# A change to a kernel

A Trainium2 kernel in raw Bass. Each change is traced through the code before it is run; then its result is given, and at the end why.

## The inputs

From the reference program:

~~~python
kernel_name = 'mk_gnn_resnorm_d4_gnn_r16_9bc49c'
~~~

The reference program's inputs, by name, type and shape:

~~~text
x: float32 [3125, 128]
src: int32 [50000]
dst: int32 [50000]
edge_attr_128: float32 [50000, 128]
edge_weight: float32 [50000]
L0_gnn_W1: float32 [128, 128]
L0_gnn_b1: float32 [128]
L0_gnn_W2: float32 [128, 128]
L0_gnn_b2: float32 [128]
L0_gnn_W3: float32 [128, 128]
L0_gnn_b3: float32 [128]
L1_gnn_weight_l: float32 [128, 128]
L1_gnn_weight_r: float32 [128, 128]
L1_gnn_att: float32 [1, 4, 32]
L1_gnn_bias: float32 [128]
L2_gnn_W_f: float32 [384, 128]
L2_gnn_b_f: float32 [128]
L2_gnn_W_s: float32 [384, 128]
L2_gnn_b_s: float32 [128]
L3_gnn_conv_W: float32 [10, 128, 128]
L3_gnn_conv_b: float32 [10, 128]
L3_gnn_ln_g: float32 [10, 128]
L3_gnn_ln_b: float32 [10, 128]
L3_gnn_res_W: float32 [128, 128]
L3_gnn_res_b: float32 [128]
L3_gnn_res_g: float32 [128]
L3_gnn_res_beta: float32 [128]
~~~

## The kernel

This version passes the check below. Parts that the changes do not touch are left out, as marked.

~~~python
import numpy as np
import concourse.bass as bass
from concourse import mybir
F32 = mybir.dt.float32
I32 = mybir.dt.int32
BF16 = mybir.dt.bfloat16
F32R = mybir.dt.float32r
ALU = mybir.AluOpType
ACT = mybir.ActivationFunctionType
AX = mybir.AxisListType
N = 3125
E = 50000
# ... lines 13 to 96 left out
        before = c["h_t"][0:ER, 2 * EC:3 * EC].bitcast(I32)
# ... lines 98 to 601 left out
PQ = 4
FILLERS = 6
KP = NU + NS - 1
KP += -KP % 32
NPB = KP // PQ
# ... lines 607 to 620 left out
        self.after = sb("pairs_up_to_tile", [NS - 1, 1])
# ... lines 622 to 1368 left out
def attention(nc, c, d, att, rows, acc, meanwhile):
    from contextlib import ExitStack
    with ExitStack() as ctx:
# ... lines 1372 to 1416 left out
        (s_in, s_ps, s_at, s_fs, s_fr, s_cl, s_oht, s_far, s_oh, s_z, s_lo, s_u, s_s, s_sc, s_T, s_up, s_lt, s_r, s_rc, s_rn, s_bd,
         s_fl, s_dp, s_c, s_cc, s_hf, s_tp, s_d, s_k, s_kk, s_sl, s_x, s_w, s_wc, s_msg, s_A, s_rs, s_O, s_hv) = (c["sems"].take("att_" + n) for n in names)
# ... lines 1419 to 1425 left out
        LATE, AHEAD = NPB + 2 - BEHIND, 2
# ... lines 1427 to 1429 left out
        def _(pool):
            for b in range(NPB):
# ... lines 1432 to 1436 left out
            for b in range(NPB - HOLD, NPB):
                pool.wait_ge(s_g[b % HOLD], 16 * PQ * (b // HOLD + 1))
            for s0, n in GROUPS:
                pool.wait_ge(s_O, min(NU + s0 + n, KP))
# ... lines 1441 to 1443 left out
        def _(sp):
            with nc.allow_non_contiguous_dma(reason="one value to a partition"):
                sp.dma_start(att_c[:, :], att.rearrange("o h f -> (h f) o")).then_inc(s_in, 16)
            for b in range(NPB):
# ... lines 1448 to 1460 left out
            for b in range(NPB - 4, NPB):
# ... lines 1462 to 1465 left out
        def _(pe):
# ... lines 1467 to 1517 left out
            def scatter(b):
                pe.wait_ge(s_msg, b + 1)
                pe.wait_ge(s_oh, b + 1)
                if b >= LATE:
                    pe.wait_ge(s_O, PQ * (b - 1))
                elif b >= 1:
                    pe.wait_ge(s_O, PQ * b)
# ... lines 1525 to 1531 left out
            for i in range(NPB + BEHIND + 1):
# ... lines 1533 to 1536 left out
                if 2 <= i <= NPB + 1:
# ... lines 1538 to 1544 left out
                if 1 <= i < NPB:
                    keep_busy(i - 1)
                if i < NPB:
                    terms(i)
        @block.scalar
        def _(act):
# ... lines 1551 to 1601 left out
            for i in range(NPB + BEHIND):
# ... lines 1603 to 1608 left out
                if 1 <= i <= NPB:
# ... lines 1610 to 1614 left out
                if 0 <= i - BEHIND + AHEAD < NPB:
# ... lines 1616 to 1618 left out
        def _(dve):
# ... lines 1620 to 1692 left out
            def merge(b):
                tile = four(nc, dve, c["pair_tile"], b, NS - 1)
                s = b // PER_SB
                dve.wait_ge(s_A, b + 1)
                carries = b % PER_SB == 0 and b
                if carries:
                    dve.wait_ge(s_sl, s + 1)
                    dve.wait_ge(s_O, PQ * b)
                    for w in range(2):
                        heads = acc[:, w, bass.ds(tile[0], 1), :].rearrange("r o (h f) -> r (o h) f", h=HEADS)
                        vec.tensor_tensor(heads, heads, scale[:, :].unsqueeze(2).to_broadcast([T, HEADS, HW]), ALU.mult).then_inc(s_rs, 1)
                for q in range(PQ):
                    k = b * PQ + q
                    dve.wait_ge(s_O, k - 1) if k >= 2 else dve.wait_ge(s_cl, 1)
                    if carries and q < 2:
                        dve.wait_ge(s_rs, 2 * s)
                    o = acc[:, q % 2, bass.ds(tile[q], 1), :].rearrange("r o f -> r (o f)")
                    vec.tensor_tensor(o, o, sums(b)[0:T, q // 2, (q % 2) * SW:(q % 2 + 1) * SW], ALU.add).then_inc(s_O, 1)
            onehots_t(0)
            for i in range(NPB + BEHIND + 1):
                if BEHIND <= i < NPB + BEHIND:
                    message(i - BEHIND)
                if 1 <= i <= NPB:
# ... lines 1716 to 1720 left out
                if i + 1 < NPB:
# ... lines 1722 to 1726 left out
                if i > BEHIND:
                    merge(i - BEHIND - 1)
# ... lines 1729 to 1745 left out
def bridge_and_gate(nc, c, d, br, acc, rows, ea, w_f, w_s, ly, room):
    from contextlib import ExitStack
    with ExitStack() as ctx:
# ... lines 1749 to 1792 left out
        names = ("weights_loaded", "weights_negated", "sums_cleared", "onehot", "onehot_t", "edge_t", "edge_t_copied",
                 "core_sum", "core_sum_read", "core_abs", "core_exp", "log", "softplus", "gate", "messages", "pair_sums", "node_sums", "columns_summed",
                 "places_copied")
        (s_w, s_wn, s_cl, s_oh, s_oht, s_eT, s_et, s_z, s_zr, s_ab, s_ex, s_ln, s_sp, s_gt, s_msg, s_A, s_O, s_fin, s_pl) = (
# ... lines 1797 to 1809 left out
        def _(pool):
# ... lines 1811 to 1814 left out
            for b in range(NPB):
# ... lines 1816 to 1820 left out
            for b in range(NPB - 4, NPB):
                pool.wait_ge(s_g[b % 4], 16 * PQ * (b // 4 + 1))
        @block.sync
        def _(sp):
# ... lines 1825 to 1841 left out
            for b in range(4, NPB):
# ... lines 1843 to 1846 left out
            for b in range(NPB - 4, NPB):
# ... lines 1848 to 1850 left out
        def _(pe):
# ... lines 1852 to 1913 left out
            def scatter(b):
                pe.wait_ge(s_msg, b + 1)
                if b >= 1:
                    pe.wait_ge(s_O, PQ * b)
# ... lines 1918 to 1938 left out
            for b in range(NPB):
                if b + 2 < NPB:
                    transposes(b + 2)
                if b + 1 < NPB:
# ... lines 1943 to 1945 left out
            scatter(NPB - 1)
        @block.scalar
        def _(act):
# ... lines 1949 to 1969 left out
            def copy_edges(b):
                act.wait_ge(s_eT, b + 1)
                if b >= 2:
                    act.wait_ge(s_z, b - 1)
                nc.scalar.copy(e_t[:, b % 2, :], p_e[:, :]).then_inc(s_et, 1)
            def gate(b):
                act.wait_ge(s_sp, b + 1)
                nc.scalar.activation(gate_of(b), sp_[:, :, 0:D], ACT.Exp, scale=-1.0).then_inc(s_gt, 1)
            act.wait_ge(s_e, 1)
            for i in range(NG_ + 3):
                if there(i):
                    squares(i)
                if there(i - 3) and (i - 3) % 2:
                    store(act, i - 3)
                if there(i):
                    deviation(i)
            for g in range(NG_ + 1):
                if there(g):
                    first_part(g)
                if there(g - 1):
                    second_part(g - 1)
                if g in (3, 4):
                    copy_edges(g - 3)
            for b in range(NPB):
                act.wait_ge(s_zr, b + 1)
                if b >= 1:
                    act.wait_ge(s_ln, b)
                nc.scalar.activation(ab[:, :, :], z[:, b % 2, :, :], ACT.Abs).then_inc(s_ab, 1)
                if b + 2 < NPB:
                    copy_edges(b + 2)
                if b >= 1:
                    gate(b - 1)
                act.wait_ge(s_ab, b + 1)
                nc.scalar.activation(ab[:, :, :], ab[:, :, :], ACT.Exp, scale=-1.0).then_inc(s_ex, 1)
                act.wait_ge(s_ex, b + 1)
                nc.scalar.activation(core_of(b), ab[:, :, :], ACT.Ln, bias=1.0).then_inc(s_ln, 1)
            gate(NPB - 1)
        @block.vector
        def _(dve):
            vec = nc.vector
            vec.memset(eps[:, :], EPS).then_inc(s_e, 1)
            def normed(g):
                s0, n = GROUPS[g]
                a = acc[:, 0, s0:s0 + n, :].rearrange("r s (h f) -> r s h f", h=HEADS)
                vec.tensor_scalar(den[:, g % 2, 0:n, :], a[:, :, :, HF:HW].rearrange("r s h o -> r s (h o)"), 1e-16, None, ALU.max).then_inc(s_sg, 1)
                dve.wait_ge(s_sg, g + 1)
                vec.reciprocal(inv[:, g % 2, 0:n, :], den[:, g % 2, 0:n, :]).then_inc(s_si, 1)
                dve.wait_ge(s_si, g + 1)
                if g >= 2:
                    dve.wait_ge(s_tt, g - 1)
                vec.tensor_tensor(y[:, g % 2, 0:n, :].rearrange("r s (h f) -> r (s h) f", h=HEADS), a[:, :, :, 0:HF].rearrange("r s h f -> r (s h) f"),
                                  inv[:, g % 2, 0:n, :].rearrange("r s h -> r (s h)").unsqueeze(2).to_broadcast([T, n * HEADS, HF]), ALU.mult).then_inc(s_y, 1)
            def added(g):
                s0, n = GROUPS[g]
                dve.wait_ge(s_tt, g + 1)
                if g >= 2:
                    dve.wait_ge(s_c, g - 1)
                vec.scalar_tensor_tensor(t[:, g % 2, 0:n * T].rearrange("f (s r) -> f s r", r=T), p_t[:, 0:n, 0:T], br.att_bias[:, 0:1],
                                         c["x_t"][:, s0 * T:(s0 + n) * T].rearrange("f (s r) -> f s r", r=T), ALU.add, ALU.add).then_inc(s_t, 1)
            def scaled(g):
                s0, n = GROUPS[g]
                dve.wait_ge(s_dv, g + 1)
                vec.tensor_tensor(c["x_t"][:, s0 * T:(s0 + n) * T], p_c[:, g % 2, 0:n * T], sq[:, g % 2, 0:n * T], ALU.mult).then_inc(s_o, 1)
            def biased(g):
                n = GROUPS[g][1]
                dve.wait_ge(s_ms, g + 1)
                if g >= 4:
                    dve.wait_ge(s_st[g % 4], 32)
                vec.tensor_tensor(stage[g % 4][:, 0:n, :], p_src[g % 2][:, 0:n, :], br.bias[:, :].unsqueeze(1).to_broadcast([T, n, W]), ALU.add).then_inc(s_sc, 1)
            def rest(g):
                s0, n = GROUPS[g]
                dve.wait_ge(s_p0, g + 1)
                if g >= 3:
                    dve.wait_ge(s_p2, g - 2)
                vec.tensor_tensor(full[:, g % 3, 0:n, :], p_tgt[g % 2][:, 0:n, :], rows[:, 0, s0:s0 + n, :], ALU.subtract).then_inc(s_r, 1)
            def third_part(g):
                s0, n = GROUPS[g]
                dve.wait_ge(s_p1, g + 1)
                vec.tensor_tensor(rows[:, 2, s0:s0 + n, :], full[:, g % 3, 0:n, :], rows[:, 1, s0:s0 + n, :], ALU.subtract).then_inc(s_p2, 1)
            def copy_places(b):
# ... lines 2050 to 2055 stand in the diff
                if b >= 2:
                    dve.wait_ge(s_z, b - 1)
                vec.tensor_scalar(oht[:, b % 2, :], dr[0:T, b % 4, :], c["lane"][0:T, 0:1], None, ALU.is_equal).then_inc(s_oht, 1)
                if b >= 4:
                    dve.wait_ge(s_A, b - 3)
                dve.wait_ge(s_pl, b // 3 + 1)
                place = places[:, b % 3 * PQ:(b % 3 + 1) * PQ]
                vec.tensor_tensor(oh[:, b % 4, :, :], c["ramp"][:, 0:T].unsqueeze(1).to_broadcast([128, PQ, T]),
                                  place.unsqueeze(2).to_broadcast([128, PQ, T]), ALU.is_equal).then_inc(s_oh, 1)
            def add(b):
                dve.wait_ge(s_z, b + 1)
                dve.wait_ge(s_g[b % 4], 16 * PQ * (b // 4 + 1))
                if b >= 2:
                    dve.wait_ge(s_sp, b - 1)
                vec.tensor_tensor(z[:, b % 2, :, :], core_of(b), xj[:, b % 4, :, :], ALU.add).then_inc(s_zr, 1)
            def softplus(b):
                dve.wait_ge(s_ln, b + 1)
                if b >= 1:
                    dve.wait_ge(s_msg, b)
                vec.scalar_tensor_tensor(sp_[:, :, :], z[:, b % 2, :, :], 0.0, core_of(b), ALU.max, ALU.add).then_inc(s_sp, 1)
            def message(b):
                dve.wait_ge(s_gt, b + 1)
                dve.wait_ge(s_oh, b + 1)
                if b >= 2:
                    dve.wait_ge(s_A, b - 1)
                vec.tensor_tensor(msg[:, b % 2, :, :], gate_of(b), sp_[:, :, D:W], ALU.mult).then_inc(s_msg, 1)
            def merge(b):
                node = four(nc, dve, c["pair_node"], b, N - T)
                dve.wait_ge(s_A, b + 1)
                for q in range(PQ):
                    k = b * PQ + q
                    dve.wait_ge(s_O, k - 1) if k >= 2 else dve.wait_ge(s_cl, 1)
                    o = (odd if q % 2 else c["h_t"])[:, bass.ds(node[q], T)]
                    vec.tensor_tensor(o, o, p_a[:, q * T:(q + 1) * T], ALU.add).then_inc(s_O, 1)
            def fold(b):
                for j, (c0, n) in enumerate(SPANS):
                    if DONE[j] == b:
                        dve.wait_ge(s_O, PQ * (b + 1))
                        cols = slice(c0, c0 + n)
                        vec.tensor_tensor(c["h_t"][:, cols], c["h_t"][:, cols], odd[:, cols], ALU.add).then_inc(s_fin, 1)
                        dve.wait_ge(s_fin, j + 1)
            normed(0)
            normed(1)
            for i in range(NG_ + 3):
                if there(i):
                    added(i)
                if there(i + 2):
                    normed(i + 2)
                if i == 0:
                    dve.wait_ge(br.s_w, br.LOADS)
                    vec.tensor_scalar(br.w[:, :, 0:D], br.w[:, :, 0:D], -1.0, None, ALU.mult).then_inc(br.s_n, 1)
                    vec.tensor_scalar(br.bias[:, 0:D], br.bias[:, 0:D], -1.0, None, ALU.mult).then_inc(br.s_n, 1)
                if i == 3:
                    dve.wait_ge(br.s_n, 2)
                if there(i - 3):
                    biased(i - 3)
                if there(i - 1):
                    scaled(i - 1)
                if i == 3:
                    dve.wait_ge(s_w, 32)
                    vec.tensor_scalar(we[:, 0:D], we[:, 0:D], -1.0, None, ALU.mult).then_inc(s_wn, 1)
                if i == 7:
                    copy_places(0)
                if i in (7, 8):
                    onehots(i - 7)
            for g in range(NG_ + 1):
                if there(g):
                    rest(g)
                if there(g - 1):
                    third_part(g - 1)
            add(0)
# ... lines 2127 to 2146 stand in the diff
            fold(NPB - 1)
def graph_network(nc, a, out):
    from contextlib import ExitStack
    c = shared_tensors(nc)
    c["sems"].begin(c)
    d = dram_scratch(nc)
    c["adj_stored"] = [c["sems"].take(f"adjacency_columns_stored_{k}") for k in range(2)]
    c["dinv_loaded"], c["dinv_stored"] = c["sems"].take("dinv_loaded"), c["sems"].take("dinv_stored")
    L = a["L3_gnn_conv_W"].shape[0]
    deep = {n: [a["L3_gnn_" + n][l] for l in range(L)] for n in ("conv_W", "conv_b", "ln_g", "ln_b")}
    layers, middle = ExitStack(), ExitStack()
    lz = Layers(nc, c, layers, "deep", deep["conv_W"] + [a["L3_gnn_res_W"]], [deep["conv_b"] + [a["L3_gnn_res_b"]], deep["ln_g"] + [a["L3_gnn_res_g"]],
                                                                              deep["ln_b"] + [a["L3_gnn_res_beta"]]], True)
    near = middle.enter_context(nc.sbuf_tensor("near_room", [128, PARTS * NS * D // 2], F32))
    rows = near[0:T, :].bitcast(BF16).rearrange("r (p s f) -> r p s f", p=PARTS, s=NS)
    with ExitStack() as held:
        sb, _ = scope(nc, held)
        columns = sb("adjacency_columns", [128, 2, NS, BW])
        c["dinv_rows"] = sb("dinv_rows", [NS, T])
        ly = Layers(nc, c, held, "gcn", [a[f"L0_gnn_W{i}"] for i in (1, 2, 3)], [[a[f"L0_gnn_b{i}"] for i in (1, 2, 3)]], False, columns)
        with ExitStack() as ctx:
            sb, _ = scope(nc, ctx)
            c["degree_parts"] = sb("degree_parts", [NS, NSP * BW])
            c["lane_words"] = sb("lane_words", [128, 4, 128 * GC])
            c["extra_bounds"] = sb("extra_bounds", [1, NSP + 1], I32)
            c["extra_cells"] = sb("extra_cells", [128, UO])
            c["extra_column"] = sb("extra_column", [1, UO], I32)
            c["extra_first"] = sb("extra_first", [1, UO], I32)
            c["extra_edge_step"] = sb("extra_edge_step", [128, GC])
            c["group_begun"] = sb("group_begun", [128, GC, UO])
            c["group_steps"] = sb("group_steps", [128, GC, 128])
            edge_lanes(nc, c, d, a["src"], a["dst"], a["edge_weight"], a["x"], columns)
            build_adjacency(nc, c, d, columns, ly)
        path = EdgePath(nc, c, d, held, a["src"], a["dst"], near)
        norm = NormTail(nc, c, held, "norm0", c["x_t"], path.work)
        gcn_layers(nc, c, d, ly, norm, path=path, tables=TablesTail(nc, c, d, held, norm, (a["L1_gnn_weight_l"], a["L1_gnn_weight_r"]), rows, near, path))
    c["sems"].end()
    wf, ws = a["L2_gnn_W_f"], a["L2_gnn_W_s"]
    with middle:
        sb, _ = scope(nc, middle)
        wide = sb("wide_room", [128, 2 * NS * HEADS * (HF + 1)])
        acc = wide[0:T, :].rearrange("r (w s f) -> r w s f", w=2, s=NS)
        br = Bridge(nc, c, middle)
        attention(nc, c, d, a["L1_gnn_att"], rows, acc,
                  lambda sp: br.load(sp, nc, wf, ws, a["L2_gnn_b_f"], a["L2_gnn_b_s"], a["L1_gnn_bias"]))
        target = sb("gate_target_rows", [T, PARTS, NS, 2 * D], BF16)
        lz.take_weights()
        bridge_and_gate(nc, c, d, br, acc, target, a["edge_attr_128"], wf, ws, lz, (near, wide))
    c["sems"].end()
    with layers as ctx:
        lz.make_ring(nc, ctx)
        branch = Residual(nc, c, ctx, L)
        gcn_layers(nc, c, d, lz, None, branch=branch, nodes=NodesNorm(nc, c, ctx, branch.sum, out), head=NormHead(nc, c, "norm2"))
_INS = ['x', 'src', 'dst', 'edge_attr_128', 'edge_weight', 'L0_gnn_W1', 'L0_gnn_b1', 'L0_gnn_W2', 'L0_gnn_b2', 'L0_gnn_W3', 'L0_gnn_b3',
        'L1_gnn_weight_l', 'L1_gnn_weight_r', 'L1_gnn_att', 'L1_gnn_bias', 'L2_gnn_W_f', 'L2_gnn_b_f', 'L2_gnn_W_s', 'L2_gnn_b_s',
        'L3_gnn_conv_W', 'L3_gnn_conv_b', 'L3_gnn_ln_g', 'L3_gnn_ln_b', 'L3_gnn_res_W', 'L3_gnn_res_b', 'L3_gnn_res_g', 'L3_gnn_res_beta']
def kernel(**inputs):
    import numpy as _np
    import concourse.bacc as _bacc
    from concourse import mybir as _mybir
    from concourse.bass_utils import run_bass_kernel_spmd as _run
    nc = _bacc.Bacc("TRN2", target_bir_lowering=False, num_devices=1)
    arrays, args = {}, {}
    for name in _INS:
        a = _np.ascontiguousarray(inputs[name])
        if name == 'edge_attr_128':
            rows = _np.zeros((E + EB, D), a.dtype)
            rows[:E] = a
            a = rows
        arrays[f"in_{name}_dram"] = a
        args[name] = nc.dram_tensor(f"in_{name}_dram", a.shape, _mybir.dt.from_np(a.dtype), kind="ExternalInput").ap()
    out = nc.dram_tensor("out_dram", (N, D), F32, kind="ExternalOutput").ap()
    graph_network(nc, args, out)
    r = _run(nc, [arrays], core_ids=[0])
    return r.results[0]["out_dram"]
~~~

## The check

Each version is built for the chip and then run in the instruction-level simulator with its race detector on. The run must end, and the outputs must be finite and agree with the reference within bounds. A version can fail by a data race, a semaphore race, a deadlock, NaN or inf, wrong values, a read of memory that it has not written, or a refusal by the build. The simulator fills memory that was never written with NaN and refuses most reads of bytes that still belong to an earlier tile.

## Change 1, to the kernel above

~~~diff
--- before.py
+++ after.py
@@ -2050,6 +2050,7 @@
                 n = min(3, NPB - b) * PQ
                 if b:
                     dve.wait_ge(s_oh, b)
+                    dve.wait_ge(s_O, PQ * (b - 3))
                 vec.tensor_copy(places[:, 0:n], c["pair_dst"][:, b * PQ:b * PQ + n]).then_inc(s_pl, 1)
             def onehots(b):
                 dve.wait_ge(s_dr[b % 4], 16 * (b // 4 + 1))
@@ -2127,20 +2128,19 @@
             for b in range(NPB):
                 if b >= 1:
                     softplus(b - 1)
+                if b >= 2:
+                    merge(b - 2)
+                    fold(b - 2)
+                if b % 3 == 1 and 3 < b + 2 < NPB:
+                    copy_places(b + 2)
                 if b + 2 < NPB:
                     onehots(b + 2)
                 if b >= 1:
                     message(b - 1)
                 if b + 1 < NPB:
                     add(b + 1)
-                else:
-                    softplus(b)
-                if b >= 1:
-                    merge(b - 1)
-                if 1 <= b < NPB - 1:
-                    fold(b - 1)
-                if b % 3 == 0 and b + 3 < NPB:
-                    copy_places(b + 3)
+            softplus(NPB - 1)
+            merge(NPB - 2)
             message(NPB - 1)
             fold(NPB - 2)
             merge(NPB - 1)
~~~

### Trace

1. The diff, hunk by hunk.
 - Hunk 1: `copy_places(b)` gains `dve.wait_ge(s_O, PQ * (b - 3))` under `if b:`, ahead of the copy into `places`. The copy still increments `s_pl`.
 - Hunk 2a: `merge` and `fold` move from b-1, late in the trip, to b-2, right after `softplus(b - 1)`. They touch `p_a`, `h_t`, `odd`, `s_A`, `s_O`, `s_fin`.
 - Hunk 2b: the call to `copy_places` changes from `b % 3 == 0 and b + 3 < NPB` with argument b+3 to `b % 3 == 1 and 3 < b + 2 < NPB` with argument b+2, placed before `onehots(b + 2)`.
 - Hunk 2c: `softplus(NPB - 1)` leaves the `else` and goes after the loop, with `merge(NPB - 2)` behind it.

2. Size of NPB. `KP += -KP % 32` makes KP a multiple of 32, and `NPB = KP // PQ` with PQ = 4 makes NPB a multiple of 8. KP is positive, so NPB is at least 8, and trips b = 0 to 7 all exist.

3. The new wait in `copy_places`. For argument 3 it would be `s_O >= 0`, which is met at once. For argument 6, called at b = 4, it is `s_O >= 12`. By then merges 0, 1 and 2 are issued earlier on the same queue (merge(2) in trip 4 comes just before), and they give 12 increments of `s_O`. For the general argument a = b+2, PQ*(b-1) is what merges 0 to b-2 supply. The wait is satisfiable. The other wait, `s_oh >= a`, needs onehots 0 to a-1, and onehots(b+1) was issued in trip b-1. Both close.

4. Can the earlier merge block? In trip b, `merge(b - 2)` waits `s_A >= b - 1`, which PE gives after scatter(b-2). Scatter(b-2) needs `s_msg >= b - 1` and `s_O >= PQ*(b-2)`. Message(b-2) is issued in trip b-1 and merge(b-3) in trip b-1. For b = 2: merge(0) needs `s_A` 1, scatter(0) needs `s_msg` 1, and message(0) is in trip 1. For b = 7: merge(5) needs `s_A` 6, message(5) is in trip 6 and merge(4) in trip 6. No cycle appears in these lines.

5. Does `p_a` get overwritten before merge reads it? Scatter(b) keeps `pe.wait_ge(s_O, PQ * b)`, so matmuls of batch b start only when merge(b-1) has counted all four additions. The delay of merge only delays PE. That wait closes it.

6. The tail. `softplus(NPB - 1)` waits `s_ln >= NPB` and `s_msg >= NPB - 1`. Message(NPB-2) is in the last trip. The Ln of the last batch needs `s_ab`, `s_ex` and the add of batch NPB-1, issued in trip NPB-2. `gate(NPB - 1)` on ACT then waits `s_sp >= NPB`, which this softplus supplies, and `message(NPB - 1)` waits the gate. Merge(NPB-2) needs scatter(NPB-2), with message(NPB-2) issued. In the last trip fold(NPB-3) has been done, and folds NPB-2 and NPB-1 follow, so each fold index 0 to NPB-1 is still visited once and in order. Fold(NPB-2) waits `s_O >= PQ*(NPB-1)`, given by merge(NPB-2). Sound.

7. Which batches of places are copied? Before the loop, at i == 7, `copy_places(0)` runs and `s_pl` becomes 1 with places for batches 0, 1, 2. The old loop called `copy_places(3)` at b = 0, 6 at b = 3, and so on. The new condition runs thus:
 - b = 0: 0 % 3 is 0, no call.
 - b = 1: 1 % 3 is 1, but `3 < b + 2` is 3 < 3, false. No call.
 - b = 2, 3: the remainders are 2 and 0, no call.
 - b = 4: 3 < 6 < NPB, `copy_places(6)`.
 - b = 7 would copy 9 if NPB is larger than 9.
 So `copy_places(3)` has no call anywhere in the loop.

8. Who needs it? `onehots(b)` holds `dve.wait_ge(s_pl, b // 3 + 1)`. Onehots(0) and (1), at i in (7, 8), need 1. Onehots(2), in trip 0, needs 1. Onehots(3), in trip b = 1, needs 3 // 3 + 1 = 2. At that moment `s_pl` is 1.

9. Can another increment bring `s_pl` to 2? The only printed `.then_inc(s_pl, 1)` is in `copy_places`. The next call is in trip 4, behind onehots(3) on the same vector instruction stream, so it cannot be reached while the sequencer stands at the wait. The semaphore is named "places_copied", and the old schedule produced exactly b // 3 + 1 by these copies alone: 1 after the prologue, 2 after trip 0, 3 after trip 3. Extra increments hidden elsewhere would contradict that count. The loop section is printed in full by the diff, and a copy for batch 3 is not in it.

10. What do the other engines do then? DVE has issued softplus(0) but message(0) sits after onehots(3) in trip 1, so `s_msg` stays 0. PE waits in `scatter(0)` at `s_msg >= 1`. ACT, in its loop, needs `s_zr` for batch 2, which comes from `add(2)`, also behind the wait. Nothing is left that can move DVE.

11. Does something fail sooner? Trip 0 executes only onehots(2) and add(1), in unchanged form and relative order; the dropped merge and copy there were `copy_places(3)` only. In trip 1 softplus(0) keeps its wait `s_ln >= 1`. No new unordered access is made before the block: `places` is not rewritten, and `merge(0)` has not started.

12. Forecast. The moved merge and the tail close, and the new `s_O` wait is satisfiable. The strict `3 <` drops the copy for batches 3 to 5, and onehots(3) waits for `s_pl` 2 on every schedule. The vector queue should stop in trip b = 1 of the gate loop, taking PE and ACT with it: a deadlock, certain rather than possible.

Verdict before the run: it deadlocks (chance of passing: 3 in 100).

### Result

The version deadlocked.

~~~text
DeadlockException: Deadlock detected!
simulate(): machine quiescent with 22 timeline(s) still parked — deadlock:
  Core 0: DVE waits for an instruction of its own.
  The program has branches, so an instruction said to be still to come may never run.
  Core 0: DVE is stuck at I-47065 (TensorTensor, kernel.py:2064): gate_places_copied (Sem207) is 1 and must be >= 2. DVE I-47213 (TensorCopy, kernel.py:2054) would add 1, but comes 58 instructions after this wait, on the same engine; 32 more instructions would add to it.
  Core 0: SP is stuck at I-30642 (DMACopy, kernel.py:1829): gate_onehot_t (Sem193) is 4 and must be >= 5. DVE I-47112 (TensorScalarPtr, kernel.py:2059) would add 1, but comes 18 instructions after I-47065, where DVE is stuck; 99 more instructions would add to it.
  Core 0: PL is stuck at I-29101 (RegisterMove, just before kernel.py:1819): gate_core_sum_read (Sem197) is 2 and must be >= 3. DVE I-47072 (TensorTensor, kernel.py:2071) would add 1, but comes 4 instructions after I-47065, w
~~~

## Trying a fix

Steps 7 to 9 found it: `gate_places_copied` is 1 and must be >= 2 for DVE at `onehots(3)`, and the named TensorCopy is `copy_places(6)`. The repair must supply the copy for batch 3 ahead of `onehots(3)` in trip 1, so the strict bound goes. The message is cut at PL.

~~~diff
--- before.py
+++ after.py
@@ -2132,5 +2132,5 @@
                     merge(b - 2)
                     fold(b - 2)
-                if b % 3 == 1 and 3 < b + 2 < NPB:
+                if b % 3 == 1 and b + 2 < NPB:
                     copy_places(b + 2)
                 if b + 2 < NPB:
~~~

Trip 1 now issues `copy_places(3)` ahead of `onehots(3)`. Its wait for `s_oh` 3 is met by `onehots(2)` of trip 0, its `s_O` count is 0, and later copies follow every three trips. The new risk is that the first stop hid an unordered access or a cycle through left-out PE lines, now that the moved merges really run. The printed waits cover the shared buffers, so a pass is likely. Chance of passing: 88 in 100.

The patched version passed the check.

The run confirms the whole change with the guard's lower bound gone; the patched version was not run on a chip. The patch cures the fault: the copy for batch 3 is issued ahead of its first reader. It keeps every other part of the change. The moved merges, the new tail and the added `s_O` wait passed together, none tested alone. That the waits cover the shared buffers rested in part on left-out lines of PE and Pool; what backs it is the pass in the simulator.

## Why change 1 failed

The deciding rule comes from the code and the message: a queue that waits for an increment which only its own later instruction can make never moves. Before the change, `copy_places(b + 3)` at `b % 3 == 0` refilled in trip 0, one trip ahead of `onehots(3)`. A chip would hang too (not run); the Trainium skill's hang page names an unsatisfiable semaphore wait as a usual cause.

The trace in hindsight. Steps 7 to 9 decided it, and they hold. The message also confirms step 10 in that `s_zr` stands at 2 with `add(2)` behind the block. Step 4 rested on left-out lines for the increment of `s_A`, and steps 4 and 10 for PE's issue order; the message is cut before it names where PE or ACT stands. The patched version keeps the moved merge, the new tail and the extra `s_O` wait, so its pass settles in the simulator that the three together neither deadlock nor race.

To carry over. When a periodic refill moves to another trip and its guard is rewritten, list the arguments the new guard admits, the first one above all, and compare the running count with what each consumer waits for, those on the same queue above all.
